# A change to a kernel

A Trainium2 kernel in raw Bass. Each change is traced through the code before it is run; then its result is given, and at the end why.

## The inputs

From the reference program:

~~~python
kernel_name = 'mk_prb_d2_jaxref_r8_400f1a'
~~~

The reference program's inputs, by name, type and shape:

~~~text
L0_attn_hidden_states: float32 [4, 512, 128]
L0_attn_w_q: float32 [1024, 128]
L0_attn_w_k: float32 [256, 128]
L0_attn_w_v: float32 [256, 128]
L0_attn_w_o: float32 [128, 1024]
L0_attn_w_kgen: float32 [3, 128]
L0_attn_b_kgen: float32 [3]
L0_attn_w_conv: float32 [128, 1, 3]
L0_attn_b_conv: float32 [128]
L0_ffn_ln1_w: float32 [128]
L0_ffn_ln1_b: float32 [128]
L0_ffn_w_qkv: float32 [128, 384]
L0_ffn_w_proj: float32 [128, 128]
L0_ffn_ln2_w: float32 [128]
L0_ffn_ln2_b: float32 [128]
L0_ffn_gate_w: float32 [128, 8]
L0_ffn_gate_b: float32 [8]
L0_ffn_w1: float32 [8, 128, 512]
L0_ffn_w2: float32 [8, 512, 128]
L1_attn_WQ: float32 [128, 128]
L1_attn_WK: float32 [128, 128]
L1_attn_WV: float32 [128, 128]
L1_ffn_W_fc: float32 [512, 128]
L1_ffn_W_proj: float32 [128, 512]
~~~

## The kernel

This version passes the check below. Parts that the changes do not touch are left out, as marked.

~~~python
from contextlib import ExitStack
import numpy as np
import concourse.bass as bass
from concourse import mybir
F32 = mybir.dt.float32
F32R = mybir.dt.float32r
BF16 = mybir.dt.bfloat16
ALU = mybir.AluOpType
ACT = mybir.ActivationFunctionType
AX_X = mybir.AxisListType.X
P = 128
BATCH, SEQ, D = 4, 512, 128
NT = BATCH * SEQ // P
QT = SEQ // P
KT = SEQ // P
GROUPS = 4
HG = 4
HDA = 64
CH = 64
NCH = SEQ // CH
HDB = 8
ITERS = BATCH * GROUPS
# ... lines 23 to 26 left out
SCALE_B = float(1.0 / np.sqrt(HDB))
SCALE_C = float(1.0 / np.sqrt(D))
C_ID, C_NEG, C_SELB, C_BD, C_SELL, C_CAUSAL, C_COL = 0, 128, 256, 384, 512, 640, 768
C_N = 768 + 24
def constant_columns():
# ... lines 32 to 37 left out
    for kt in range(KT):
# ... lines 39 to 43 left out
    c[:, k + 1] = -1.0 * ((r % 32 >= 9) & (r % 32 < 17))
    c[:, k + 2] = -1.0 * ((r % 32 >= 17) & (r % 32 < 25))
    c[:, k + 3] = -1.0 * ((r % 32 >= 8) & (r % 32 < 16))
# ... lines 47 to 69 stand in the diff
                             "epilogue": (EPILOGUE, N_PRO + N_BODY * (ITERS - 1))}[section]
        self.place = {u: first + n for n, u in enumerate(self.order)}
        self.it = it
        self.section = section
    def slot(self, use):
        return self.place[use] % SLOTS
    def before(self, use):
        n = self.order.index(use)
        return self.order[n - SLOTS] if n >= SLOTS else None
    def filled(self, use):
        n = self.place[use] + 1
        return self.it * N_BODY + n if self.section == "body" else n
def build(nc, x, w_q, w_k, w_v, w_o, w_kgen, b_kgen, w_conv, b_conv, ln1_w, ln1_b, w_qkv, w_proj,
          ln2_w, ln2_b, gate_w, gate_b, w1, w2, c_wq, c_wk, c_wv, w_fc, w_pj, consts, out):
    with ExitStack() as ctx:
        def sb(name, shape, dt=F32):
            return ctx.enter_context(nc.sbuf_tensor(name, shape, dt))
# ... lines 87 to 93 stand in the diff
        acc2 = sb("acc2", [P, NT, D])
        hT = sb("hT", [P, BATCH * SEQ])
        uT = sb("uT", [P, BATCH * SEQ])
        wqT = sb("wqT", [P, GROUPS, HG, HDA])
        wkT = sb("wkT", [P, GROUPS, HDA])
        w2all = sb("w2all", [P, GROUPS, 2, P])
        wA = sb("wA", [P, HG + 1, 2, HDA])
        wB = sb("wB", [P, 2, P])
        woT = sb("woT", [P, 2 * GROUPS, D])
        wpP = sb("wpP", [P, GROUPS, D])
# ... lines 104 to 112 stand in the diff
        KBj = sb("KBj", [P, HG, SEQ], F32R)
# ... lines 114 to 123 stand in the diff
        cf = sb("cf", [P, SEQ])
        cfh = sb("cfh", [P, SEQ], F32R)
        cfl = sb("cfl", [P, SEQ], F32R)
        oB = sb("oB", [P, SEQ])
        rB = sb("rB", [P, SEQ])
        oA = sb("oA", [P, 2, SEQ])
# ... lines 130 to 137 left out
        ps = ctx.enter_context(nc.psum_tensor("ps", [P, 8, 512], F32))
        ident = cst[:, C_ID:C_ID + P]
        def col(n):
            return cst[:, C_COL + n:C_COL + n + 1]
# ... lines 142 to 154 left out
        s_cst = sem("constants_loaded")
# ... lines 156 to 161 left out
        s_pset = sem("gpsimd_constants")
# ... lines 163 to 189 left out
        s_vvc = sem("L1_values_copied")
        ring_full = sem("score_tile_filled")
        s_wA = sem("wA_ready")
# ... lines 193 to 220 stand in the diff
        s_cfl = sem("factor_low")
        s_wts = sem("eA_weighted")
        s_ota = sem("outA_filled")
        s_otb = sem("outB_filled")
        s_oA = sem("outA_copied")
        s_oB = sem("outB_copied")
        s_lb = sem("outB_sums_filled")
        s_rB = sem("outB_reciprocal")
        s_yB = sem("outB_scaled")
        s_acc = sem("outputs_added")
# ... lines 231 to 253 left out
        s_sp = sem("spike_step")
# ... lines 255 to 289 left out
        N_PSET = 5 + 3 + 2 * 3 * GROUPS
        @block.sync
        def _(sp):
            for b in range(BATCH):
                sp.dma_start(acc1[:, b * QT:(b + 1) * QT, :], x_v[:, b * QT:(b + 1) * QT, :]).then_inc(s_x, 16)
            sp.dma_start(raw[:, 0:8, :], w_q.rearrange("(n p) d -> p n d", p=P)).then_inc(s_w, 16)
            sp.dma_start(raw[:, 8:10, :], w_k.rearrange("(n p) d -> p n d", p=P)).then_inc(s_w, 16)
            sp.dma_start(raw[:, 10:12, :], w_v.rearrange("(n p) d -> p n d", p=P)).then_inc(s_w, 16)
            sp.dma_start(raw[:, 12:20, :], w_o.rearrange("o (n d) -> o n d", d=P)).then_inc(s_w, 16)
            sp.dma_start(raw[:, 20:24, :], w_fc.rearrange("(n p) d -> p n d", p=P)).then_inc(s_w, 16)
            sp.dma_start(raw[:, 24:28, :], w_pj.rearrange("o (n d) -> o n d", d=P)).then_inc(s_w, 16)
# ... lines 301 to 307 stand in the diff
            w2_p = w2.rearrange("(i u) (n p) d -> i u p n d", u=2, p=P)
            with sp.Fori(1, EXPERTS // 2) as i:
                for u in range(2):
                    sp.wait_ge(s_yf, i * 8 + (4 * u + 4))
                    sp.dma_start(w1f[:, u, :], w1_p[i, u]).then_inc(s_m1[u], 16)
                    sp.dma_start(w2f[:, u], w2_p[i, u]).then_inc(s_m2[u], 16)
# ... lines 314 to 318 left out
        def _(pool):
# ... lines 320 to 324 left out
            g.memset(maxB[:], 0.0).then_inc(s_pset, 1)
            pool.wait_ge(s_pset, 5)
            wp_v = w_proj.rearrange("(g j i) d -> j i g d", j=HG, i=HDB)
            for j in range(HG):
                g.dma_start(wpP[32 * j:32 * j + HDB, :, :], wp_v[j]).then_inc(s_wpj, 16)
            pool.wait_ge(s_cst, 16)
# ... lines 331 to 337 stand in the diff
            pool.wait_ge(s_qkv, 16)
            for k in range(2):
                src = qkv_raw[:, k * P:(k + 1) * P].rearrange("p (a e) -> p a e", e=HDB)
                for r in range(3):
                    dst = w2all[:, :, k, :].rearrange("p g (j m) -> p g j m", m=32)[:, :, :, 1 + HDB * r:1 + HDB * (r + 1)]
                    for q in range(GROUPS):
                        g.tensor_copy(dst[:, q], src[:, HG * q:HG * q + HG, :]).then_inc(s_pset, 1)
            def copy_wA(g_idx):
                q = wqT[:, bass.ds(g_idx, 1), :, :].rearrange("p g h e -> p (g h) e")
                k = wkT[:, bass.ds(g_idx, 1), :]
                for c in range(2):
                    g.tensor_copy(wA[:, 0:HG, c, :], q).then_inc(s_wA, 1)
# ... lines 350 to 356 stand in the diff
                g.tensor_copy(VB[:, :, :, 0:HDB],
                              vb_all[:, bass.ds(b_idx * QT, QT), bass.ds(g_idx * HG, HG), :]).then_inc(s_VB, 1)
# ... lines 359 to 383 stand in the diff
            s = nc.scalar
            act.dma_start(cst[:], consts).then_inc(s_cst, 16)
            act.dma_start(qkv_raw, w_qkv).then_inc(s_qkv, 16)
            act.dma_start(cols[:, 0:3], w_conv.rearrange("d a k -> d (a k)")).then_inc(s_col, 16)
            for n, a in enumerate((b_conv, ln1_w, ln1_b, ln2_w, ln2_b)):
# ... lines 389 to 394 left out
            def deviation(n):
                src, dst = ((xc, sq), (xc, sq), (zn, zsq), (yn, ynsq))[n]
# ... lines 397 to 422 left out
            for b in range(BATCH):
                act.wait_ge(s_ut, b + 1)
                s.activation(uT[:, b * SEQ:(b + 1) * SEQ], ps[:, 4 + b, :], ACT.Identity, scale=cols[:, 4:5],
                             bias=cols[:, 5:6]).then_inc(s_utc, 1)
            act.wait_ge(s_z, 1)
            s.activation(small[:, DYN:DYN + 12], small[:, DYN:DYN + 12], ACT.Exp, scale=-1.0).then_inc(s_ez, 1)
            for n in range(8):
                act.wait_ge(s_v, n + 1)
                s.copy(v_all[:, 2 * n:2 * n + 2], ps[:, n, :].rearrange("p (t g e) -> p t g e", t=2, g=GROUPS)).then_inc(s_vc, 1)
            for n in range(4):
                act.wait_ge(s_v, 9 + n)
                s.copy(vb_all[:, 4 * n:4 * n + 4].rearrange("p t h e -> p (t h e)"), ps[:, n, :]).then_inc(s_vc, 1)
# ... lines 435 to 490 stand in the diff
                s.activation(zT[:, b * SEQ:(b + 1) * SEQ], ps[:, b, :], ACT.Identity, scale=cols[:, 6:7],
                             bias=cols[:, 7:8]).then_inc(s_ztc, 1)
            act.wait_ge(s_ztc, BATCH)
            s.copy(zH, zT).then_inc(s_zh, 1)
            s.sem_inc(s_hr, 1)
            s.sem_inc(s_hr, 1)
# ... lines 497 to 529 left out
        def _(pe):
# ... lines 531 to 561 left out
            for n in range(4):
                pe.wait_ge(s_vc, n + 1)
                for q in range(4):
                    k = 4 * n + q
                    m = t.matmul(ps[:, n, P * q:P * q + P], uT[:, k * P:(k + 1) * P], qkv_raw[:, 256:384],
                                 start=True, stop=True)
# ... lines 568 to 580 stand in the diff
                    pe.wait_ge(*consumed(last, it))
# ... lines 582 to 649 stand in the diff
                            pe.wait_ge(s_KBj, it * 4 + (j + 1))
# ... lines 651 to 736 stand in the diff
            pe.wait_ge(s_ztc, BATCH)
            for n in range(NT):
                m = t.matmul(ps[:, 4, 8 * n:8 * n + 8], zT[:, n * P:(n + 1) * P], gw[:], start=True, stop=True)
# ... lines 740 to 743 left out
            with pe.Fori(0, EXPERTS // 2) as i:
                def outputs(n):
# ... lines 746 to 749 left out
                    for q in range(QT):
                        for f in range(FB):
                            mm = t.matmul(ps[:, 4 + tb, q * P:(q + 1) * P], hid[:, n % 2, f, q * P:(q + 1) * P],
                                          w2f[:, u, f, :], start=(f == 0), stop=(f == FB - 1))
                    mm.then_inc(s_yf, 1)
                for n in range(8):
# ... lines 756 to 759 left out
                    for h in range(2):
                        pe.wait_ge(s_hr, i * 16 + (2 * n + h + 1))
                        for q in range(2):
                            f = 2 * h + q
                            for k, (w, z) in enumerate(((w1h, zH), (w1l, zH), (w1h, zL))):
                                mm = t.matmul(ps[:, f, :], w[:, u, f * P:(f + 1) * P], z[:, tb * SEQ:(tb + 1) * SEQ],
# ... lines 766 to 817 left out
        def _(dve):
# ... lines 819 to 851 left out
            v.tensor_tensor(dyn, ps[:, 0, 0:12].rearrange("p (b k) -> p b k", k=3),
                            kgb[:].unsqueeze(1).broadcast_to([P, BATCH, 3]), ALU.add).then_inc(s_z, 1)
            dve.wait_ge(s_ez, 1)
            link(v.tensor_scalar(dyn, dyn, 1.0, None, ALU.add))
            link(v.reciprocal(dyn, dyn))
            link(v.tensor_reduce(small[:, GATE:GATE + BATCH], dyn, AX_X, ALU.add))
            link(v.tensor_scalar(small[:, GATE:GATE + BATCH], small[:, GATE:GATE + BATCH], 1.0 / 3.0, None, ALU.mult))
# ... lines 859 to 936 stand in the diff
            v.tensor_tensor(zL, zT, zH.bitcast(F32), ALU.subtract).then_inc(s_zl, 1)
            dve.wait_ge(s_gl, 1)
            link(v.tensor_tensor(lg[:], ps[:, 4, 0:NT * EXPERTS].rearrange("p (n e) -> p n e", n=NT),
                                 gb[:].unsqueeze(1).broadcast_to([P, NT, EXPERTS]), ALU.add))
            link(v.tensor_reduce(small[:, 0:NT], lg[:], AX_X, ALU.max))
# ... lines 942 to 971 left out
            with dve.Fori(0, BATCH) as b:
# ... lines 973 to 976 left out
                for q in range(QT):
# ... lines 978 to 980 left out
                    v.tensor_tensor(dg, dg, cst[:, C_CAUSAL:C_CAUSAL + P], ALU.add).then_inc(s_lm, 1)
                    dve.wait_ge(s_lm, b * 8 + (2 * q + 1))
                    v.tensor_reduce(small[:, 8 + q:9 + q], sc, AX_X, ALU.max).then_inc(s_lm, 1)
                    dve.wait_ge(s_lm, b * 8 + (2 * q + 2))
                    v.tensor_scalar(small[:, LX + q:LX + q + 1], small[:, 8 + q:9 + q], -SCALE_C, None, ALU.mult).then_inc(s_lx, 1)
# ... lines 986 to 996 stand in the diff
                for _ in range(4):
                    spike(v.scalar_tensor_tensor(tmp, mem, 0.9, y, ALU.mult, ALU.add))
                    spike(v.tensor_tensor(mem, tmp, spk, ALU.subtract))
# ... lines 1000 to 1036 left out
~~~

## The check

Each version is built for the chip and then run in the instruction-level simulator with its race detector on. The run must end, and the outputs must be finite and agree with the reference within bounds. A version can fail by a data race, a semaphore race, a deadlock, NaN or inf, wrong values, a read of memory that it has not written, or a refusal by the build. The simulator fills memory that was never written with NaN and refuses most reads of bytes that still belong to an earlier tile. The race detector takes semaphore waits and drains, with what follows from them, as order. Queue order serves between TensorE's matmuls and transposes, except in the row-tile case below; on another engine it does not order a compute instruction's write after an earlier compute instruction's read, whatever the distance. It also counts as data races, when nothing orders them, two engines on one PSUM bank and 32-partition quadrant, reads included; two matmuls from different row tiles of one tiling mode into one bank and quadrant; and two Pool instructions in which different Q7 cores both read or both write the same 16 partitions, the cores being counted from each operand's start partition. A wait on an engine's compute instruction covers its earlier compute instructions. Most reads of SBUF or PSUM bytes last written under another tensor's name are refused, padding included.

## Change 1, to the kernel above

~~~diff
--- before.py
+++ after.py
@@ -47,23 +47,27 @@
     for j in range(HG):
         c[:, k + 4 + j] = r // 32 == j
         c[:, k + 8 + j] = r == 32 * j
+    c[:, k + 20] = 1e-9
     c[:, k + 12:k + 12 + EXPERTS] = EXPERTS - np.arange(EXPERTS)
     return c
-S1 = [("SA", 0, 0), ("SA", 0, 1), ("SA", 1, 0), ("PB", 0, 0), ("SA", 1, 1), ("PB", 0, 1),
-      ("SA", 2, 0), ("PB", 1, 0), ("SA", 2, 1), ("PB", 1, 1), ("SA", 3, 0), ("PB", 2, 0),
-      ("SA", 3, 1), ("PB", 2, 1), ("PB", 3, 0), ("PB", 3, 1)]
-S2 = [("qA", 0), ("qA", 1), ("kA",)]
-S3 = []
-for _j in range(HG):
-    for _h in range(2):
-        S3 += [("BC", _j, _h), ("SB", _j, _h), ("PA", _j, _h)]
-BODY = [("qkB",)] + S1 + S2 + S3 + [("y",)]
-PROLOGUE = S2 + [u for u in S3 if u[0] == "PA"]
-NEXT = set(PROLOGUE)
-EPILOGUE = [u for u in BODY if u not in NEXT]
+STEPS = [
+    ("SA", 0, 0), ("SA", 0, 1), ("SA", 1, 0), ("PB", 0, 0), ("SA", 1, 1), ("PB", 0, 1), ("SA", 2, 0), ("PB", 1, 0),
+    ("SA", 2, 1), ("PB", 1, 1), ("SA", 3, 0), ("PB", 2, 0), ("SA", 3, 1), ("PB", 2, 1), ("PB", 3, 0), ("PB", 3, 1),
+    ("qA", 0), ("L",), ("r",), ("cw",), ("mB",), ("qA", 1), ("TOT",), ("kA",), ("ct",),
+    ("SB", 0, 0), ("SB", 1, 0), ("cf",), ("cfh",), ("SB", 2, 0), ("cfl",), ("SB", 3, 0), ("PA", 0, 0), ("PA", 0, 1),
+    ("VB", 0), ("PA", 1, 0), ("SB", 0, 1), ("PA", 1, 1), ("SB", 1, 1), ("BC", 0, 0), ("SB", 2, 1), ("BC", 0, 1),
+    ("SB", 3, 1), ("PA", 2, 0), ("VB", 1), ("BC", 1, 0), ("PA", 2, 1), ("BC", 1, 1), ("LB",), ("PA", 3, 0),
+    ("PA", 3, 1), ("BC", 2, 0), ("VA", 0), ("BC", 2, 1), ("mA", 0), ("BC", 3, 0), ("BC", 3, 1), ("mA", 1), ("yB",),
+    ("VA", 1), ("qkB",), ("yA",)]
+FILLS = ("SA", "PB", "BC", "SB", "yA", "yB", "qA", "kA", "qkB", "PA", "mA")
+NEXT = ("qA", "kA", "qkB", "PA", "mA")
+PRO_STEPS = [u for u in STEPS if u[0] in NEXT]
+EPI_STEPS = [u for u in STEPS if u[0] not in NEXT]
+PROLOGUE, BODY, EPILOGUE = ([u for u in steps if u[0] in FILLS] for steps in (PRO_STEPS, STEPS, EPI_STEPS))
 N_PRO, N_BODY = len(PROLOGUE), len(BODY)
 SLOTS = 3
 assert N_BODY % SLOTS == 0
+assert BODY[-3:] == [("yB",), ("qkB",), ("yA",)] and PROLOGUE[-3:] == [("mA", 0), ("mA", 1), ("qkB",)]
 class Ring:
     def __init__(self, section, it):
         self.order, first = {"prologue": (PROLOGUE, 0), "body": (BODY, N_PRO),
@@ -87,7 +91,6 @@
         def sem(name):
             return ctx.enter_context(nc.semaphore(name))
         cst = sb("cst", [P, C_N])
-        ones_shift = sb("ones_shift", [P, HG * KT, P], BF16)
         spread = sb("spread", [P, HG * KT, P], F32R)
         neg_bf = sb("neg_bf", [P, P], BF16)
         acc1 = sb("acc1", [P, NT, D])
@@ -104,9 +107,9 @@
         v_all = sb("v_all", [P, NT, GROUPS, HDA])
         vb_all = sb("vb_all", [P, NT, GROUPS * HG, HDB])
         QA = sb("QA", [P, HG, SEQ], F32R)
-        HA = sb("HA", [P, 2, SEQ], F32R)
+        QS = sb("QS", [P, HG, SEQ], F32R)
         KAh = sb("KAh", [P, SEQ], F32R)
-        KAl = sb("KAl", [P, SEQ], F32R)
+        KS = sb("KS", [P, SEQ], F32R)
         QB = sb("QB", [P, SEQ], F32R)
         KB = sb("KB", [P, SEQ], F32R)
         HB = sb("HB", [P, 2, SEQ], F32R)
@@ -114,10 +117,9 @@
         VA = sb("VA", [P, KT, HDA])
         VB = sb("VB", [P, KT, HG, 32])
         eA = sb("eA", [P, HG, KT, SEQ])
-        eB = sb("eB", [P, 2, KT, SEQ])
-        maxA = sb("maxA", [P, QT, P], BF16)
+        eB = sb("eB", [P, HG, 2, SEQ])
+        maxA = sb("maxA", [P, QT, HG, P], BF16)
         maxB = sb("maxB", [P, QT, P], BF16)
-        shiftA = sb("shiftA", [P, SEQ], BF16)
         cr = sb("cr", [P, SEQ])
         cw = sb("cw", [P, SEQ])
         ct = sb("ct", [P, SEQ])
@@ -193,28 +195,27 @@
         s_wB = sem("wB_ready")
         s_VA = sem("VA_ready")
         s_VB = sem("VB_ready")
-        s_HA = sem("HA_rounded")
+        s_QS = sem("QS_high_ready")
         s_KAh = sem("KAh_ready")
         s_QA = sem("QA_ready")
-        s_KAl = sem("KAl_ready")
+        s_KS = sem("KS_ready")
         s_HB = sem("HB_rounded")
         s_KB = sem("KB_ready")
         s_QB = sem("QB_ready")
         s_KBj = sem("KBj_ready")
         s_maxA = sem("maxA_taken")
         s_maxB = sem("maxB_taken")
-        s_mtA = sem("shiftA_filled")
         s_shA = sem("shiftA_ready")
         s_mtB = sem("shiftB_filled")
         s_QBs = sem("QB_shifted")
         s_eA = sem("eA_ready")
         s_eB = sem("eB_ready")
         s_L = sem("chunk_sums_filled")
+        s_ln = sem("logarithm_ready")
         s_r = sem("chunk_reciprocal")
         s_sw = sem("chunk_weight_sum")
         s_tot = sem("total_filled")
         s_c1 = sem("factor_times_sum")
-        s_te = sem("total_with_eps")
         s_rt = sem("total_reciprocal")
         s_cf = sem("factor_ready")
         s_cfh = sem("factor_high")
@@ -301,7 +302,7 @@
             sp.dma_start(kg_raw, w_kgen).then_inc(s_w, 16)
             for u in range(2):
                 if u == 0:
-                    sp.wait_ge(s_acc, 2 * ITERS + 1)
+                    sp.wait_ge(s_acc, 2 * ITERS + 2)
                 sp.dma_start(w1f[:, u, :], w1[u]).then_inc(s_m1[u], 16)
                 sp.dma_start(w2f[:, u], w2[u].rearrange("(n p) d -> p n d", p=P)).then_inc(s_m2[u], 16)
             w1_p = w1.rearrange("(i u) d f -> i u d f", u=2)
@@ -331,7 +332,9 @@
             pick = ident.rearrange("p (j r) -> p j r", r=32)
             def keys(rows):
                 return pick[:, :, rows:rows + NCH].unsqueeze(3).broadcast_to([P, HG, NCH, CH])
-            g.tensor_copy(ones_shift[:].rearrange("p (j a) (b m) -> p j (a b) m", j=HG, b=2), keys(0)).then_inc(s_pset, 1)
+            g.tensor_copy(KS[64:96, :].rearrange("p (c m) -> p c m", m=CH),
+                          ident[64:96, 64:64 + NCH].unsqueeze(2).broadcast_to([32, NCH, CH])).then_inc(s_pset, 1)
+            pool.wait_ge(s_pset, 6)
             g.tensor_tensor(spread[:].rearrange("p (j a) (b m) -> p j (a b) m", j=HG, b=2), keys(0), keys(NCH),
                             ALU.add).then_inc(s_pset, 1)
             g.tensor_copy(neg_bf[:], cst[:, C_NEG:C_NEG + P]).then_inc(s_pset, 1)
@@ -350,7 +353,13 @@
                     g.tensor_copy(wA[:, HG:HG + 1, c, :], k).then_inc(s_wA, 1)
             def copy_wB(g_idx):
                 g.tensor_copy(wB[:], w2all[:, bass.ds(g_idx, 1), :, :].rearrange("p g k c -> p (g k) c")).then_inc(s_wB, 1)
-            def body(it, ring, nxt):
+            def keys_b(count):
+                pool.wait_ge(s_pset, N_PSET)
+                pool.wait_ge(s_KB, count)
+                for j in range(HG):
+                    g.tensor_scalar(KBj[:, j, :], KB[:].bitcast(F32), col(4 + j), col(8 + j), ALU.mult,
+                                    ALU.add).then_inc(s_KBj, 1)
+            def body(it, nxt):
                 g_idx = it % GROUPS
                 b_idx = it // GROUPS
                 pool.wait_ge(s_oB, it + 1)
@@ -359,25 +368,26 @@
                 pool.wait_ge(s_oA, it * 2 + 2)
                 g.tensor_copy(VA[:], v_all[:, bass.ds(b_idx * QT, QT), bass.ds(g_idx, 1), :]
                               .rearrange("p t g e -> p t (g e)")).then_inc(s_VA, 1)
-                pool.wait_ge(s_pset, N_PSET)
-                pool.wait_ge(s_KB, it + 1)
-                for j in range(HG):
-                    g.tensor_scalar(KBj[:, j, :], KB[:].bitcast(F32), col(4 + j), col(8 + j), ALU.mult,
-                                    ALU.add).then_inc(s_KBj, 1)
                 if nxt:
-                    pool.wait_ge(ring_full, ring.filled(("qkB",)))
-                    copy_wA((it + 1) % GROUPS)
+                    pool.wait_ge(s_HB, it + 1)
                     copy_wB((it + 1) % GROUPS)
                 pool.wait_ge(s_sw, it + 1)
                 g.tensor_tensor(cr[:], cr[:], cw[:], ALU.mult).then_inc(s_c1, 1)
+                if nxt:
+                    pool.wait_ge(s_KAh, it + 2)
+                    copy_wA((it + 2) % GROUPS)
+                    keys_b(it + 2)
             pool.wait_ge(s_wtc, 9)
             pool.wait_ge(s_pset, N_PSET)
             copy_wA(0)
             copy_wB(0)
+            pool.wait_ge(s_KAh, 1)
+            copy_wA(1)
+            keys_b(1)
             pool.wait_ge(s_vc, 12)
             with g.Fori(0, ITERS - 1) as it:
-                body(it, Ring("body", it), True)
-            body(ITERS - 1, Ring("epilogue", ITERS - 1), False)
+                body(it, True)
+            body(ITERS - 1, False)
             pool.wait_ge(s_wpj, 16 * HG)
         @block.scalar
         def _(act):
@@ -435,56 +445,56 @@
             def tile(ring, use):
                 r = ring.slot(use)
                 return ps[:, 2 * r:2 * r + 2, :]
-            def round_next(m, ring):
-                for p in range(2):
-                    t = tile(ring, ("qA", p))
-                    act.wait_ge(ring_full, ring.filled(("qA", p)))
-                    act.wait_ge(s_QA, m * 2 + (p + 1))
-                    s.copy(HA[:], t).then_inc(s_HA, 1)
-                t = tile(ring, ("kA",))
-                act.wait_ge(ring_full, ring.filled(("kA",)))
-                s.copy(KAh[:], t[:, 0, :]).then_inc(s_KAh, 1)
-            def shift_a(m):
-                act.wait_ge(s_mtA, m + 1)
-                s.copy(shiftA[:], ps[:, 7, :]).then_inc(s_shA, 1)
-            def body(it, ring, nxt):
-                act.wait_ge(ring_full, ring.filled(("qkB",)))
-                t = tile(ring, ("qkB",))
-                s.copy(HB[:], t).then_inc(s_HB, 1)
-                for use in S1:
-                    if use[0] == "SA":
-                        _, j, h = use
+            def reciprocal(dst, src, count, bias, out_sem):
+                s.activation(dst, src, ACT.Ln, bias=bias).then_inc(s_ln, 1)
+                act.wait_ge(s_ln, count)
+                s.activation(dst, dst, ACT.Exp, scale=-1.0).then_inc(out_sem, 1)
+            def steps(which, it, ring):
+                for use in which:
+                    kind = use[0]
+                    if kind in FILLS and kind not in ("PB", "PA", "BC", "yA", "yB"):
                         t = tile(ring, use)
                         act.wait_ge(ring_full, ring.filled(use))
+                    if kind == "SA":
+                        _, j, h = use
                         s.activation(eA[:, j, 2 * h:2 * h + 2, :], t, ACT.Exp, scale=SCALE_A).then_inc(s_eA, 1)
-                if nxt:
-                    round_next(it + 1, ring)
-                act.wait_ge(s_cf, it + 1)
-                s.copy(cfh[:], cf[:]).then_inc(s_cfh, 1)
-                for use in S3:
-                    if use[0] == "SB":
+                    elif kind == "SB":
                         _, j, h = use
-                        t = tile(ring, use)
-                        act.wait_ge(ring_full, ring.filled(use))
-                        s.activation(eB[:, j % 2, 2 * h:2 * h + 2, :], t, ACT.Exp, scale=SCALE_B).then_inc(s_eB, 1)
-                        if (j, h) == (3, 0):
-                            act.wait_ge(s_ota, it * 2 + 1)
-                            s.copy(oA[:, 0, :], ps[:, 7, :]).then_inc(s_oA, 1)
-                act.wait_ge(s_otb, it + 1)
-                s.copy(oB[:], ps[:, 6, :]).then_inc(s_oB, 1)
-                act.wait_ge(s_ota, it * 2 + 2)
-                s.copy(oA[:, 1, :], ps[:, 7, :]).then_inc(s_oA, 1)
-                if nxt:
-                    shift_a(it + 1)
-            s.sem_inc(s_eB, 1)
+                        s.activation(eB[:, j, :, :], t, ACT.Exp, scale=SCALE_B).then_inc(s_eB, 1)
+                    elif kind == "r":
+                        act.wait_ge(s_L, it + 1)
+                        reciprocal(cr[:], ps[:, 6, :], it * 3 + 1, 0.0, s_r)
+                    elif kind == "ct":
+                        act.wait_ge(s_tot, it + 1)
+                        reciprocal(ct[:], ps[:, 6, :], it * 3 + 2, col(20), s_rt)
+                    elif kind == "LB":
+                        act.wait_ge(s_lb, it + 1)
+                        reciprocal(rB[:], ps[:, 7, :], it * 3 + 3, 0.0, s_rB)
+                    elif kind == "cfh":
+                        act.wait_ge(s_cf, it + 1)
+                        s.copy(cfh[:], cf[:]).then_inc(s_cfh, 1)
+                    elif kind == "VB" and use[1] == 1:
+                        act.wait_ge(s_otb, it + 1)
+                        s.copy(oB[:], ps[:, 7, :]).then_inc(s_oB, 1)
+                    elif kind == "VA":
+                        act.wait_ge(s_ota, it * 2 + (use[1] + 1))
+                        s.copy(oA[:, use[1], :], ps[:, 6, :]).then_inc(s_oA, 1)
+                    elif kind == "qA":
+                        s.copy(QS[:, 2 * use[1]:2 * use[1] + 2, :], t).then_inc(s_QS, 1)
+                    elif kind == "kA":
+                        s.copy(KAh[:], t[:, 0, :]).then_inc(s_KAh, 1)
+                    elif kind == "mA":
+                        s.copy(QS[64:96, 2 * use[1]:2 * use[1] + 2, :], t[64:96]).then_inc(s_shA, 1)
+                    elif kind == "qkB":
+                        s.copy(HB[:], t).then_inc(s_HB, 1)
             s.sem_inc(s_oB, 1)
             s.sem_inc(s_oA, 1)
             s.sem_inc(s_oA, 1)
-            round_next(0, Ring("prologue", 0))
-            shift_a(0)
+            s.sem_inc(s_rB, 1)
+            steps(PRO_STEPS, -1, Ring("prologue", 0))
             with act.Fori(0, ITERS - 1) as it:
-                body(it, Ring("body", it), True)
-            body(ITERS - 1, Ring("epilogue", ITERS - 1), False)
+                steps(STEPS, it, Ring("body", it))
+            steps(EPI_STEPS, ITERS - 1, Ring("epilogue", ITERS - 1))
             deviation(2)
             for b in range(BATCH):
                 act.wait_ge(s_zt, b + 1)
@@ -568,13 +578,15 @@
                 m.then_inc(s_v, 1)
             def consumed(use, it):
                 kind = use[0]
-                if kind in ("SA", "SB", "PA", "PB", "BC"):
-                    sema = {"SA": s_eA, "SB": s_eB, "PA": s_maxA, "PB": s_maxB, "BC": s_wts}[kind]
-                    m = it + 1 if kind == "PA" else it
-                    return sema, m * 8 + (2 * use[1] + use[2] + 1 + (kind == "SB"))
-                if kind == "qA":
-                    return s_QA, (it + 1) * 2 + (use[1] + 2)
-                return {"kA": (s_KAl, it + 2), "qkB": (s_QB, it + 1), "y": (s_acc, it * 2 + 3)}[kind]
+                if kind in ("SA", "PA", "PB", "BC"):
+                    sema = {"SA": s_eA, "PA": s_maxA, "PB": s_maxB, "BC": s_wts}[kind]
+                    return sema, it * 8 + (2 * use[1] + use[2] + 1 + 8 * (kind == "PA"))
+                if kind == "SB":
+                    return s_eB, it * 8 + (HG * use[2] + use[1] + 1)
+                if kind in ("qA", "mA"):
+                    return (s_QA if kind == "qA" else s_shA), it * 2 + (use[1] + 3)
+                return {"kA": (s_KS, it + 2), "qkB": (s_QB, it + 2), "yB": (s_acc, it * 2 + 3),
+                        "yA": (s_acc, it * 2 + 4)}[kind]
             def open_tile(ring, use, it):
                 last = ring.before(use)
                 if last is not None:
@@ -582,68 +594,34 @@
                 elif ring.section == "prologue":
                     pe.wait_ge(s_vc, 12)
                 else:
-                    pe.wait_ge(s_maxA, it * 8 + 8)
-                    pe.wait_ge(s_eB, it * 8 + 1)
-                    pe.wait_ge(s_acc, it * 2 + 1)
+                    n = ring.order.index(use)
+                    if n == 0:
+                        pe.wait_ge(s_shA, it * 2 + 2)
+                    if n == 1:
+                        pe.wait_ge(s_QB, it + 1)
+                    else:
+                        pe.wait_ge(s_acc, it * 2 + (1 + n // 2))
                 r = ring.slot(use)
                 return ps[:, 2 * r:2 * r + 2, :]
-            def project_a(m, ring, sec):
-                pe.wait_ge(s_wA, m * 4 + 4)
-                b_idx = m // GROUPS
-                rhs = hT[:, bass.ds(b_idx * SEQ, SEQ)]
-                for p in range(2):
-                    tile = open_tile(ring, ("qA", p), sec)
-                    for q in range(2):
-                        mm = t.matmul(tile[:, q, :], wA[:, 2 * p + q].rearrange("p c e -> p (c e)"), rhs, start=True, stop=True)
-                    mm.then_inc(ring_full, 1)
-                tile = open_tile(ring, ("kA",), sec)
-                t.matmul(tile[:, 0, :], wA[:, HG].rearrange("p c e -> p (c e)"), rhs, start=True, stop=True).then_inc(ring_full, 1)
-            def max_scores_a(m, ring, sec, j, h):
-                tile = open_tile(ring, ("PA", j, h), sec)
-                if h == 0:
-                    pe.wait_ge(s_QA, m * 2 + (j // 2 + 2))
-                    if j == 0:
-                        pe.wait_ge(s_KAh, m + 1)
-                for q in range(2):
-                    k = 2 * h + q
-                    mm = t.matmul(tile[:, q, :], QA[:, j, k * P:(k + 1) * P], KAh[:], start=True, stop=True)
-                mm.then_inc(ring_full, 1)
-            def shift_rows(src, sema, count, out_sem):
-                pe.wait_ge(sema, count)
-                for q in range(QT):
-                    mm = t.matmul(ps[:, 7, q * P:(q + 1) * P], src[:, q, :], neg_bf[:], start=True, stop=True)
-                mm.then_inc(out_sem, 1)
-            def body(it, ring, nxt):
-                tile = open_tile(ring, ("qkB",), it)
-                pe.wait_ge(s_wB, it + 1)
-                rhs = uT[:, bass.ds((it // GROUPS) * SEQ, SEQ)]
-                for k in range(2):
-                    mm = t.matmul(tile[:, k, :], wB[:, k, :], rhs, start=True, stop=True)
-                mm.then_inc(ring_full, 1)
-                pe.wait_ge(s_shA, it + 1)
-                pe.wait_ge(s_KAl, it + 1)
-                def chunk_sums(j):
-                    if j == 0:
-                        pe.wait_ge(s_rB, it + 1)
-                    pe.wait_ge(s_eA, it * 8 + (2 * j + 2))
-                    for kt in range(KT):
-                        mm = t.matmul(ps[32 * j:32 * j + 32, 6, :], cst[:, C_SELL + 32 * kt:C_SELL + 32 * kt + 32],
-                                      eA[:, j, kt, :], start=(kt == 0), stop=(kt == KT - 1))
-                    if j == HG - 1:
-                        mm.then_inc(s_L, 1)
-                for use in S1:
-                    kind, j, h = use
-                    tile = open_tile(ring, use, it)
+            def negated_rows(dst, src, q):
+                return t.matmul(dst[:, q * P:(q + 1) * P], src, neg_bf[:], start=True, stop=True)
+            def steps(which, it, ring):
+                g_idx = it % GROUPS
+                for use in which:
+                    kind = use[0]
+                    if kind in FILLS:
+                        tile = open_tile(ring, use, it)
                     if kind == "SA":
+                        _, j, h = use
+                        if h == 0:
+                            pe.wait_ge(s_shA, it * 2 + (j // 2 + 1))
+                            pe.wait_ge(s_KS, it + 1)
                         for q in range(2):
                             kt = 2 * h + q
                             t.matmul(tile[:, q, :], KAh[:, kt * P:(kt + 1) * P], QA[:, j, :], start=True, stop=False)
-                            t.matmul(tile[:, q, :], KAl[:, kt * P:(kt + 1) * P], QA[:, j, :], start=False, stop=False)
-                            mm = t.matmul(tile[:, q, :], ones_shift[:, KT * j + kt, :], shiftA[:], start=False, stop=True)
-                        mm.then_inc(ring_full, 1)
-                        if h == 1 and j > 0:
-                            chunk_sums(j - 1)
-                    else:
+                            mm = t.matmul(tile[:, q, :], KS[0:96, kt * P:(kt + 1) * P], QS[0:96, j, :], start=False, stop=True)
+                    elif kind == "PB":
+                        _, j, h = use
                         if (j, h) == (0, 0):
                             pe.wait_ge(s_QB, it + 1)
                         if h == 0:
@@ -651,86 +629,114 @@
                         for q in range(2):
                             k = 2 * h + q
                             mm = t.matmul(tile[:, q, :], QB[:, k * P:(k + 1) * P], KBj[:, j, :], start=True, stop=True)
-                        mm.then_inc(ring_full, 1)
-                chunk_sums(HG - 1)
-                shift_rows(maxB, s_maxB, it * 8 + 8, s_mtB)
-                if nxt:
-                    project_a(it + 1, ring, it)
-                pe.wait_ge(s_sw, it + 1)
-                t.matmul(ps[:, 6, :], cst[:, C_BD:C_BD + P], cw[:], start=True, stop=True).then_inc(s_tot, 1)
-                def values_b(j):
-                    if j == 0:
-                        pe.wait_ge(s_te, it + 1)
-                        pe.wait_ge(s_VB, it + 1)
-                    pe.wait_ge(s_eB, it * 8 + (2 * j + 3))
-                    for kt in range(KT):
-                        mm = t.matmul(ps[32 * j:32 * j + 32, 6, :], VB[:, kt, j, :], eB[:, j % 2, kt, :],
-                                      start=(kt == 0), stop=(kt == KT - 1))
-                    if j == HG - 1:
-                        mm.then_inc(s_otb, 1)
-                def values_a(j):
-                    if j == 0:
-                        pe.wait_ge(s_QBs, it + 1)
-                        pe.wait_ge(s_VA, it + 1)
-                    if j == 2:
-                        pe.wait_ge(s_oA, it * 2 + 3)
-                    pe.wait_ge(s_wts, it * 8 + (2 * j + 2))
-                    for kt in range(KT):
-                        mm = t.matmul(ps[64 * (j % 2):64 * (j % 2) + 64, 7, :], VA[:, kt, :], eA[:, j, kt, :],
-                                      start=(kt == 0), stop=(kt == KT - 1))
-                    if j % 2:
+                    elif kind == "L":
+                        pe.wait_ge(s_oA, it * 2 + 2)
+                        pe.wait_ge(s_eA, it * 8 + 8)
+                        for kt in range(KT):
+                            for j in range(HG):
+                                mm = t.matmul(ps[32 * j:32 * j + 32, 6, :], cst[:, C_SELL + 32 * kt:C_SELL + 32 * kt + 32],
+                                              eA[:, j, kt, :], start=(kt == 0), stop=(kt == KT - 1))
+                        mm.then_inc(s_L, 1)
+                    elif kind == "TOT":
+                        pe.wait_ge(s_sw, it + 1)
+                        t.matmul(ps[:, 6, :], cst[:, C_BD:C_BD + P], cw[:], start=True, stop=True).then_inc(s_tot, 1)
+                    elif kind == "mB":
+                        pe.wait_ge(s_rB, it + 1)
+                        pe.wait_ge(s_maxB, it * 8 + 8)
+                        for q in range(QT):
+                            mm = negated_rows(ps[:, 7, :], maxB[:, q, :], q)
+                        mm.then_inc(s_mtB, 1)
+                    elif kind == "VB":
+                        h = use[1]
+                        if h == 0:
+                            pe.wait_ge(s_QBs, it + 1)
+                            pe.wait_ge(s_VB, it + 1)
+                        pe.wait_ge(s_eB, it * 8 + (HG * h + HG))
+                        for q in range(2):
+                            kt = 2 * h + q
+                            for j in range(HG):
+                                mm = t.matmul(ps[32 * j:32 * j + 32, 7, :], VB[:, kt, j, :], eB[:, j, q, :],
+                                              start=(kt == 0), stop=(kt == KT - 1))
+                        if h == 1:
+                            mm.then_inc(s_otb, 1)
+                    elif kind == "LB":
+                        pe.wait_ge(s_oB, it + 2)
+                        t.matmul(ps[:, 7, :], cst[:, C_SELB:C_SELB + P], oB[:], start=True, stop=True).then_inc(s_lb, 1)
+                    elif kind == "VA":
+                        p = use[1]
+                        if p == 0:
+                            pe.wait_ge(s_rt, it + 1)
+                            pe.wait_ge(s_VA, it + 1)
+                        else:
+                            pe.wait_ge(s_oA, it * 2 + 3)
+                        pe.wait_ge(s_wts, it * 8 + (4 * p + 4))
+                        for kt in range(KT):
+                            for q in range(2):
+                                mm = t.matmul(ps[64 * q:64 * q + 64, 6, :], VA[:, kt, :], eA[:, 2 * p + q, kt, :],
+                                              start=(kt == 0), stop=(kt == KT - 1))
                         mm.then_inc(s_ota, 1)
-                for use in S3:
-                    kind, j, h = use
-                    if kind == "PA":
-                        if nxt:
-                            max_scores_a(it + 1, ring, it, j, h)
-                        if h == 1 and j > 0:
-                            values_b(j - 1)
-                            values_a(j - 1)
-                        continue
-                    tile = open_tile(ring, use, it)
-                    if kind == "BC":
+                    elif kind == "BC":
+                        _, j, h = use
                         if (j, h) == (0, 0):
                             pe.wait_ge(s_cfl, it + 1)
                         for q in range(2):
                             mm = t.matmul(tile[:, q, :], spread[:, KT * j + 2 * h + q, :], cfl[:], start=True, stop=True)
-                    else:
+                    elif kind == "SB":
+                        _, j, h = use
                         if (j, h) == (0, 0):
                             pe.wait_ge(s_QBs, it + 1)
                         for q in range(2):
                             kt = 2 * h + q
                             mm = t.matmul(tile[:, q, :], KBj[:, j, kt * P:(kt + 1) * P], QB[:], start=True, stop=True)
-                    mm.then_inc(ring_full, 1)
-                values_b(HG - 1)
-                values_a(HG - 1)
-                if nxt:
-                    pe.wait_ge(s_oA, it * 2 + 4)
-                    shift_rows(maxA, s_maxA, it * 8 + 16, s_mtA)
-                pe.wait_ge(s_oB, it + 2)
-                t.matmul(ps[:, 6, :], cst[:, C_SELB:C_SELB + P], oB[:], start=True, stop=True).then_inc(s_lb, 1)
-                tile = open_tile(ring, ("y",), it)
-                g_idx = it % GROUPS
-                pe.wait_ge(s_oA, it * 2 + 4)
-                for q in range(QT):
-                    for p in range(2):
-                        t.matmul(tile[:, 0, q * P:(q + 1) * P], oA[:, p, q * P:(q + 1) * P],
-                                 woT[:, bass.ds(g_idx * 2 + p, 1), :].rearrange("p n d -> p (n d)"), start=(p == 0), stop=(p == 1))
-                pe.wait_ge(s_yB, it + 1)
-                for q in range(QT):
-                    mm = t.matmul(tile[:, 1, q * P:(q + 1) * P], oB[:, q * P:(q + 1) * P],
-                                  wpP[:, bass.ds(g_idx, 1), :].rearrange("p n d -> p (n d)"), start=True, stop=True)
-                mm.then_inc(ring_full, 1)
+                    elif kind == "qA":
+                        p = use[1]
+                        if p == 0:
+                            pe.wait_ge(s_wA, it * 4 + 8)
+                        for q in range(2):
+                            mm = t.matmul(tile[:, q, :], wA[:, 2 * p + q].rearrange("p c e -> p (c e)"),
+                                          hT[:, bass.ds((it + 1) // GROUPS * SEQ, SEQ)], start=True, stop=True)
+                    elif kind == "kA":
+                        mm = t.matmul(tile[:, 0, :], wA[:, HG].rearrange("p c e -> p (c e)"),
+                                      hT[:, bass.ds((it + 1) // GROUPS * SEQ, SEQ)], start=True, stop=True)
+                    elif kind == "qkB":
+                        pe.wait_ge(s_wB, it + 2)
+                        for k in range(2):
+                            mm = t.matmul(tile[:, k, :], wB[:, k, :], uT[:, bass.ds((it + 1) // GROUPS * SEQ, SEQ)],
+                                          start=True, stop=True)
+                    elif kind == "PA":
+                        _, j, h = use
+                        if h == 0:
+                            pe.wait_ge(s_QA, it * 2 + (j // 2 + 3))
+                            pe.wait_ge(s_KAh, it + 2)
+                        for q in range(2):
+                            k = 2 * h + q
+                            mm = t.matmul(tile[:, q, :], QA[:, j, k * P:(k + 1) * P], KAh[:], start=True, stop=True)
+                    elif kind == "mA":
+                        p = use[1]
+                        pe.wait_ge(s_maxA, it * 8 + (4 * p + 12))
+                        for j in range(2):
+                            for q in range(QT):
+                                mm = negated_rows(tile[:, j, :], maxA[:, q, 2 * p + j, :], q)
+                    elif kind == "yB":
+                        pe.wait_ge(s_yB, it + 1)
+                        for q in range(QT):
+                            mm = t.matmul(tile[:, 0, q * P:(q + 1) * P], oB[:, q * P:(q + 1) * P],
+                                          wpP[:, bass.ds(g_idx, 1), :].rearrange("p n d -> p (n d)"), start=True, stop=True)
+                    elif kind == "yA":
+                        pe.wait_ge(s_oA, it * 2 + 4)
+                        for q in range(QT):
+                            for p in range(2):
+                                mm = t.matmul(tile[:, 0, q * P:(q + 1) * P], oA[:, p, q * P:(q + 1) * P],
+                                              woT[:, bass.ds(g_idx * 2 + p, 1), :].rearrange("p n d -> p (n d)"),
+                                              start=(p == 0), stop=(p == 1))
+                    if kind in FILLS:
+                        mm.then_inc(ring_full, 1)
             pe.wait_ge(s_pset, N_PSET)
-            pro = Ring("prologue", 0)
-            project_a(0, pro, 0)
-            for use in PROLOGUE[3:]:
-                max_scores_a(0, pro, -1, use[1], use[2])
-            shift_rows(maxA, s_maxA, 8, s_mtA)
+            steps(PRO_STEPS, -1, Ring("prologue", 0))
             pe.wait_ge(s_wpj, 16 * HG)
             with pe.Fori(0, ITERS - 1) as it:
-                body(it, Ring("body", it), True)
-            body(ITERS - 1, Ring("epilogue", ITERS - 1), False)
+                steps(STEPS, it, Ring("body", it))
+            steps(EPI_STEPS, ITERS - 1, Ring("epilogue", ITERS - 1))
             pe.wait_ge(s_nrm, 3)
             for n in range(4):
                 transposed(zn, n, n).then_inc(s_zt, 1)
@@ -859,78 +865,70 @@
             for b in range(BATCH):
                 v.tensor_scalar(hT[:, b * SEQ:(b + 1) * SEQ], cacc[:, b, :], cols[:, 3:4],
                                 small[:, GATE + b:GATE + b + 1], ALU.add, ALU.mult).then_inc(s_h, 1)
-            v.sem_inc(s_QA, 1)
-            v.sem_inc(s_rB, 1)
+            v.sem_inc(s_acc, 1)
             v.sem_inc(s_acc, 1)
             def tile(ring, use):
                 r = ring.slot(use)
                 return ps[:, 2 * r:2 * r + 2, :]
-            def split_next(m, ring):
-                for p in range(2):
-                    dve.wait_ge(s_HA, m * 2 + (p + 1))
-                    v.scalar_tensor_tensor(QA[:, 2 * p:2 * p + 2, :], HA[:].bitcast(F32), col(0), tile(ring, ("qA", p)),
-                                           ALU.mult, ALU.add).then_inc(s_QA, 1)
-                dve.wait_ge(s_KAh, m + 1)
-                v.tensor_tensor(KAl[:], tile(ring, ("kA",))[:, 0, :], KAh[:].bitcast(F32), ALU.subtract).then_inc(s_KAl, 1)
-            def max_a(m, ring, j, h):
-                use = ("PA", j, h)
-                dve.wait_ge(ring_full, ring.filled(use))
-                v.tensor_reduce(maxA[:, 2 * h:2 * h + 2, 32 * j:32 * j + NCH],
-                                tile(ring, use).rearrange("p q (c k) -> p q c k", c=NCH), AX_X, ALU.max).then_inc(s_maxA, 1)
-            def body(it, ring, nxt):
-                dve.wait_ge(s_HB, it + 1)
-                t = tile(ring, ("qkB",))
-                v.scalar_tensor_tensor(KB[:], HB[:, 1, :].bitcast(F32), col(2), t[:, 1, :], ALU.mult, ALU.add).then_inc(s_KB, 1)
-                v.scalar_tensor_tensor(QB[:], HB[:, 0, :].bitcast(F32), col(1), t[:, 0, :], ALU.mult, ALU.add).then_inc(s_QB, 1)
-                for use in S1:
-                    if use[0] == "PB":
+            def steps(which, it, ring):
+                for use in which:
+                    kind = use[0]
+                    if kind in FILLS:
+                        t = tile(ring, use)
+                    if kind in ("PB", "PA", "BC", "yA", "yB"):
+                        dve.wait_ge(ring_full, ring.filled(use))
+                    if kind == "PB":
                         _, j, h = use
-                        dve.wait_ge(ring_full, ring.filled(use))
-                        v.tensor_reduce(maxB[:, 2 * h:2 * h + 2, 32 * j:32 * j + 1], tile(ring, use), AX_X,
-                                        ALU.max).then_inc(s_maxB, 1)
-                dve.wait_ge(s_L, it + 1)
-                v.reciprocal(cr[:], ps[:, 6, :]).then_inc(s_r, 1)
-                dve.wait_ge(s_r, it + 1)
-                v.tensor_tensor(cw[:], ps[:, 6, :], cr[:], ALU.mult).then_inc(s_sw, 1)
-                dve.wait_ge(s_mtB, it + 1)
-                v.tensor_tensor(QB[:], QB[:].bitcast(F32), ps[:, 7, :], ALU.add).then_inc(s_QBs, 1)
-                if nxt:
-                    split_next(it + 1, ring)
-                dve.wait_ge(s_tot, it + 1)
-                v.tensor_scalar(ct[:], ps[:, 6, :], 1e-9, None, ALU.add).then_inc(s_te, 1)
-                dve.wait_ge(s_te, it + 1)
-                v.reciprocal(ct[:], ct[:]).then_inc(s_rt, 1)
-                dve.wait_ge(s_rt, it + 1)
-                dve.wait_ge(s_c1, it + 1)
-                v.tensor_tensor(cf[:], cr[:], ct[:], ALU.mult).then_inc(s_cf, 1)
-                dve.wait_ge(s_cfh, it + 1)
-                v.scalar_tensor_tensor(cfl[:], cfh[:].bitcast(F32), col(3), cf[:], ALU.mult, ALU.add).then_inc(s_cfl, 1)
-                for use in S3:
-                    kind, j, h = use
-                    if kind == "BC":
-                        dve.wait_ge(ring_full, ring.filled(use))
+                        v.tensor_reduce(maxB[:, 2 * h:2 * h + 2, 32 * j:32 * j + 1], t, AX_X, ALU.max).then_inc(s_maxB, 1)
+                    elif kind == "PA":
+                        _, j, h = use
+                        v.tensor_reduce(maxA[:, 2 * h:2 * h + 2, j, 64:64 + NCH],
+                                        t.rearrange("p q (c k) -> p q c k", c=NCH), AX_X, ALU.max).then_inc(s_maxA, 1)
+                    elif kind == "BC":
+                        _, j, h = use
                         e = eA[:, j, 2 * h:2 * h + 2, :]
-                        v.tensor_tensor(e, e, tile(ring, use), ALU.mult).then_inc(s_wts, 1)
-                    elif kind == "PA" and nxt:
-                        max_a(it + 1, ring, j, h)
-                dve.wait_ge(s_lb, it + 1)
-                v.reciprocal(rB[:], ps[:, 6, :]).then_inc(s_rB, 1)
-                dve.wait_ge(s_rB, it + 2)
-                v.tensor_tensor(oB[:], oB[:], rB[:], ALU.mult).then_inc(s_yB, 1)
-                dve.wait_ge(ring_full, ring.filled(("y",)))
-                dve.wait_ge(s_acc, it * 2 + 1)
-                for k, acc in enumerate((acc1, acc2)):
-                    a = acc[:, bass.ds((it // GROUPS) * QT, QT), :]
-                    y = tile(ring, ("y",))[:, k, :].rearrange("p (q d) -> p q d", q=QT)
-                    v.tensor_tensor(a, a, y, ALU.add).then_inc(s_acc, 1)
-            pro = Ring("prologue", 0)
-            split_next(0, pro)
-            for use in PROLOGUE[3:]:
-                max_a(0, pro, use[1], use[2])
+                        v.tensor_tensor(e, e, t, ALU.mult).then_inc(s_wts, 1)
+                    elif kind == "cw":
+                        dve.wait_ge(s_r, it + 1)
+                        v.tensor_tensor(cw[:], ps[:, 6, :], cr[:], ALU.mult).then_inc(s_sw, 1)
+                    elif kind == "mB":
+                        dve.wait_ge(s_mtB, it + 1)
+                        v.tensor_tensor(QB[:], QB[:].bitcast(F32), ps[:, 7, :], ALU.add).then_inc(s_QBs, 1)
+                    elif kind == "qA":
+                        p = use[1]
+                        dve.wait_ge(s_QS, it * 2 + (p + 3))
+                        v.scalar_tensor_tensor(QA[:, 2 * p:2 * p + 2, :], QS[:, 2 * p:2 * p + 2, :].bitcast(F32), col(0), t,
+                                               ALU.mult, ALU.add).then_inc(s_QA, 1)
+                    elif kind == "kA":
+                        dve.wait_ge(s_pset, N_PSET)
+                        dve.wait_ge(s_KAh, it + 2)
+                        v.tensor_tensor(KS[0:64, :], t[0:64, 0, :], KAh[0:64, :].bitcast(F32), ALU.subtract).then_inc(s_KS, 1)
+                    elif kind == "cf":
+                        dve.wait_ge(s_rt, it + 1)
+                        dve.wait_ge(s_c1, it + 1)
+                        v.tensor_tensor(cf[:], cr[:], ct[:], ALU.mult).then_inc(s_cf, 1)
+                    elif kind == "cfl":
+                        dve.wait_ge(s_cfh, it + 1)
+                        v.scalar_tensor_tensor(cfl[:], cfh[:].bitcast(F32), col(3), cf[:], ALU.mult, ALU.add).then_inc(s_cfl, 1)
+                    elif kind == "qkB":
+                        dve.wait_ge(s_HB, it + 2)
+                        v.scalar_tensor_tensor(KB[:], HB[:, 1, :].bitcast(F32), col(2), t[:, 1, :], ALU.mult,
+                                               ALU.add).then_inc(s_KB, 1)
+                        v.scalar_tensor_tensor(QB[:], HB[:, 0, :].bitcast(F32), col(1), t[:, 0, :], ALU.mult,
+                                               ALU.add).then_inc(s_QB, 1)
+                    elif kind == "LB":
+                        dve.wait_ge(s_rB, it + 2)
+                        v.tensor_tensor(oB[:], oB[:], rB[:], ALU.mult).then_inc(s_yB, 1)
+                    elif kind in ("yA", "yB"):
+                        acc = acc1 if kind == "yA" else acc2
+                        a = acc[:, bass.ds((it // GROUPS) * QT, QT), :]
+                        dve.wait_ge(s_acc, it * 2 + (2 if kind == "yA" else 1))
+                        v.tensor_tensor(a, a, t[:, 0, :].rearrange("p (q d) -> p q d", q=QT), ALU.add).then_inc(s_acc, 1)
+            steps(PRO_STEPS, -1, Ring("prologue", 0))
             with dve.Fori(0, ITERS - 1) as it:
-                body(it, Ring("body", it), True)
-            body(ITERS - 1, Ring("epilogue", ITERS - 1), False)
-            dve.wait_ge(s_acc, 2 * ITERS + 1)
+                steps(STEPS, it, Ring("body", it))
+            steps(EPI_STEPS, ITERS - 1, Ring("epilogue", ITERS - 1))
+            dve.wait_ge(s_acc, 2 * ITERS + 2)
             layer_norm(2, acc2[:], zn, zsq, zn)
             v.tensor_tensor(acc1[:], acc1[:], acc2[:], ALU.add).then_inc(s_ya, 1)
             dve.wait_ge(s_zh, 1)
@@ -986,11 +984,11 @@
                 dve.wait_ge(s_fy, b + 1)
                 y = ps[:, 6, :]
                 seq = [0]
-                STEPS = 3 + 4 * 4
+                LIF_OPS = 3 + 4 * 4
                 def spike(ins):
                     seq[0] += 1
                     ins.then_inc(s_sp, 1)
-                    dve.wait_ge(s_sp, b * STEPS + seq[0])
+                    dve.wait_ge(s_sp, b * LIF_OPS + seq[0])
                 spike(v.tensor_copy(mem, y))
                 spike(v.tensor_scalar(spk, mem, 1.0, None, ALU.is_gt))
                 spike(v.tensor_copy(cnt, spk))
~~~

### Trace

1. Hunks in order.
- Constants and schedule: `c[:, k + 20] = 1e-9`; `STEPS` replaces S1/S2/S3, with new prologue, body and epilogue orders on ring slots 0-2 (banks 0-5).
- Allocations: ones_shift, HA, KAl and shiftA go. QS [P,4,512] and KS [P,512] come. eB becomes [P,4,2,512] and maxA [P,4,4,128].
- Semaphores: s_QS, s_KS and s_ln come; s_HA, s_KAl, s_mtA and s_te go.
- Sync: the s_acc threshold rises by 1.
- Pool: one-hot KS[64:96]; wA copied two ahead; `keys_b`.
- ACT: reciprocals as Ln then Exp; QS, KAh and HB copies.
- PE: one `steps` walker; L, TOT and VA use bank 6; mB, VB and LB use bank 7.
- DVE: the same walker; s_acc starts at 2, and the s_QA and s_rB pre-increments leave DVE.
- Tail: `STEPS` becomes `LIF_OPS`.

2. Constants. `ps[:, 4, 8 * n:8 * n + 8]` implies EXPERTS = 8, so columns k+12..k+19 are taken and k+20 is free within the 24. The local name `STEPS` would have hidden the module list inside the DVE function; the rename removes that.

3. Ring counts. The body holds SA, PB, BC, SB and PA 8 each, plus qA 2, kA, mA 2, qkB, yB and yA: 48 = 16·3. The prologue holds 14. Body use n sits in slot (14+n)%3: 2, 0, 1 for the first three. The prologue's last three (mA0, mA1, qkB) are places 11, 12, 13, slots 2, 0, 1. The body's last three (yB, qkB, yA) are places 59, 60, 61, slots 2, 0, 1.

4. Are slots freed before the first three body uses? n=0 waits s_shA ≥ 2it+2 and s_acc ≥ 2it+1; n=1 waits s_QB ≥ it+1; n=2 waits s_acc ≥ 2it+2. At it=0, s_shA=2 covers mA0 and mA1, and s_QB=1 covers the prologue qkB in slot 1 before n=2. At it=5, yB of trip 4 leaves s_acc = 2·4+3 = 11 = 2·5+1, and yA leaves 12. At it=15 the epilogue starts with the same three uses, at a place that is also 2 mod 3. All agree.

5. `consumed` counts. At it=-1: qA gives 1, 2; PA gives 1..8; kA 1; mA 1, 2. SB fills run h=0 over j, then h=1 over j, matching `HG * use[2] + use[1] + 1`. PA, BC and PB stay in (j,h) order. `filled` gives it·48+14+n+1 in the body and the absolute place plus 1 in the epilogue.

6. Deadlock around the middle? PE: qA0, L, mB, qA1, TOT, kA, SB. ACT: qA0, r, qA1, kA, ct, SB00, SB10, cfh. DVE: qA0, cw, mB, qA1, kA, cf, cfl. TOT needs cw, cw needs r, r needs L, and L precedes TOT. SB20 reuses kA's slot and needs s_KS, which DVE reaches before cf. SB30 needs SB00's Exp, after ct, after TOT. cf needs Pool's s_c1, whose earlier Pool waits are s_oB it+1, s_oA 2it+2 and s_HB it+1, all from the previous trip or the initial increments. No cycle there.

7. Deadlock at the end? PE: BC11, LB, PA30, PA31, BC20, VA0, BC21, mA0, BC30, BC31, mA1, yB, VA1, qkB, yA. LB needs oB from ACT, which follows SB31 and VB1. mA1 reuses mA0's slot, freed by ACT after VA0's copy, whose matmul was issued earlier. VA1 needs s_wts 8it+8, and BC31 is already filled. qkB needs s_wB it+2, copied by Pool early in the trip. The queues advance.

8. Pool's look-ahead. `copy_wA(1)` waits s_KAh ≥ 1; kA is the last wA reader, so overwriting is safe. PE needs 4it+8: 4 at it=-1, 8 at it=0, both supplied. `keys_b(it + 2)` waits s_KB ≥ it+2, which follows HB, then the qkB fill, then PE's SB reads of KBj. PB waits 4it+j+1, supplied by the previous trip. The extra wA copy at it=14 has no reader.

9. Pool cores. The KS copy starts at partition 64, so cores 0 and 1 read ident[64:96], while `spread` reads those partitions with cores 4 and 5. The GPSIMD page of the Trainium skill says consecutive Pool instructions are no barrier between cores. `pool.wait_ge(s_pset, 6)` stands between, and the wait for 5 precedes the copy. The three counted setup operations still total 3, so N_PSET holds.

10. Does SA read unwritten rows? It reads KS[0:96] and QS[0:96]. KS 0-63 come from DVE (s_KS it+1) and 64-95 from Pool (PE waits N_PSET); 96-127 stay unread. QS gets all rows from the qA copies, then rows 64-95 from mA. `ident[64:96, 64:72]` gives row 64+c ones for chunk c, and maxA's columns 64..71 transpose onto rows 64+c, negated. Rows 72-95 are zero in KS. The maxA memset line is left out, as are the definitions of columns 0 to 3. K=96 from partition 0 stays at the row position of the K=128 matmul.

11. QS overwrite order. ACT's mA write follows DVE's QS read through s_QA, PE's PA, s_maxA and the mA fill. The next qA copy follows all SA reads by ring_full. KAh is rewritten after s_KS, which SA waited on.

12. eB halves. SB(j,1) overwrites eB[:, j]. Could PE still read the first half? VB0 is issued before SB01, and ACT waits for SB01's ring_full, which covers it. VB0 itself waits s_eB 8it+4, and VB1 8it+8.

13. Bank 6: L (s_oA 2it+2), Ln, cw after s_r, TOT after s_sw, Ln, VA0 after s_rt, copy, VA1 after s_oA 2it+3. Bank 7: mB after s_rB it+1, the DVE add, VB0 after s_QBs, oB, LB after s_oB it+2, Ln. No two engines meet. Interleaved `start` groups in L and VB lie in separate quadrants and VA's in separate pairs; the PSUM page makes the cleared zone one bank by the written quadrants, so partial sums survive.

14. Ln and Exp. s_ln runs 3it+1, +2, +3 in ACT order r, ct, LB. The inputs of r and LB are sums of exponentials, which the old reciprocal also needed non-zero; ct's Ln adds 1e-9 to the total through a [P,1] bias. cr's next Ln follows s_cf, which ACT waited on at cfh. ct follows the same line. rB's next write follows yB's s_yB through LB. Each DVE instruction has at most one PSUM input.

15. Accumulators and space. s_acc starts at 2 and gains 32, so 34 = 2·ITERS+2. Space removed is 4096+4096+2048+1024; added is 8192+2048+3072; net growth 2048 bytes per partition. Printed tensors come to about 198 KiB of 208; the rest is left out, so the total cannot be formed.

16. Weighing. No printed line yields a fault. The riskiest new access is the shared QS buffer with its rows 64-95 rewritten by ACT, closed by `pe.wait_ge(s_maxA, it * 8 + (4 * p + 12))` and by the s_shA wait before SA. Residual doubt lies in aliases and memsets among the left-out lines. The forecast is a pass.

Verdict before the run: it passes the check (chance of passing: 83 in 100).

### Result

The version passed the check.

## Why change 1 passed

A near version failed with a data race:

~~~text
RaceCondition: Serialization hazard (Pool instruction with Q7 core 0 reading SBUF partitions 64-79 then Pool instruction with Q7 core 4 reading SBUF partitions 64-79): the earlier instruction is Pool instruction #14 and engine Pool is only synchronized with Pool instructions through #9 when the current instruction issues; two Q7 cores both reading, or both writing, the same 16 SBUF partitions at the same time can corrupt data and hang the Pool engine (seen on trn2 hardware). Make the Pool engine wait for the earlier instruction's completion before it issues the current one.
Earlier instruction:
[cut]
~~~

From that version to this one:

~~~diff
--- before.py
+++ after.py
@@ -335,4 +335,5 @@
             g.tensor_copy(KS[64:96, :].rearrange("p (c m) -> p c m", m=CH),
                           ident[64:96, 64:64 + NCH].unsqueeze(2).broadcast_to([32, NCH, CH])).then_inc(s_pset, 1)
+            pool.wait_ge(s_pset, 6)
             g.tensor_tensor(spread[:].rearrange("p (j a) (b m) -> p j (a b) m", j=HG, b=2), keys(0), keys(NCH),
                             ALU.add).then_inc(s_pset, 1)
~~~

The near version broke in Pool's setup. The new one-hot copy writes `KS[64:96, :]` and reads `ident[64:96, 64:64 + NCH]`. Its operands start at partition 64, and cores are counted from the operand's start, so core 0 takes partitions 64-79 and core 1 takes 80-95. The next Pool instruction, the `spread` add, reads `ident` over all 128 partitions, so there core 4 reads 64-79 and core 5 reads 80-95.

`pool.wait_ge(s_pset, 6)` keeps the two apart. Five increments precede the copy, as `pool.wait_ge(s_pset, 5)` shows, and the copy's own increment makes six, so the wait covers the copy's completion.

The near version lacks only that line. Its message reports core 0, then core 4, both reading SBUF partitions 64-79, with Pool synchronized only through an earlier instruction. The cited text is cut before naming the instructions, but the pair is the KS copy and the `spread` add: the copy is the only printed Pool compute instruction in the setup whose operand starts at partition 64, and the added wait stands between the two. The rule about two cores on the same 16 partitions comes from the message and the check. The GPSIMD page of the Trainium skill adds that consecutive Pool instructions are no barrier between cores.

The trace in hindsight. The forecast was right. Step 9 decided it: it gave cores 0 and 1 for the copy, cores 4 and 5 for `spread`, and the wait for 6 between them. Recounted, 5 + 1 = 6, and three counted operations replace three, so N_PSET holds.

Other counts hold: 48 body fills, 14 prologue fills, 34 final s_acc increments, and a net 2048 bytes per partition (14336 - 12288).

Step 16 weighed QS as "the riskiest new access", while the near version's fault lies at the Pool pair of step 9.

Step 10 is false in calling the definitions of columns 0 to 3 left out: `c[:, k + 1]`, `c[:, k + 2]` and `c[:, k + 3]` are printed, and only column 0 is missing. Step 10 left the maxA memset open, and step 15 the full space total. The pass settles these for the build and simulator; a chip run is not run.

To carry over. When a Pool instruction on a partition slice starting above 0 is added, count its Q7 cores from that start and check for a completion wait or an explicit drain before a neighbouring Pool instruction if different cores would both read, or both write, the same 16 partitions in the two.
